# A change to a kernel

A Trainium2 kernel in raw Bass. Each change is traced through the code before it is run; then its result is given, and at the end why.

## The inputs

From the reference program:

~~~python
kernel_name = 'mk_gnn_resnorm_d2_gnn_r8_09f1d0'
~~~

The reference program's inputs, by name, type and shape:

~~~text
x: float32 [12500, 128]
src: int32 [200000]
dst: int32 [200000]
edge_type_8: int32 [200000]
L0_gnn_node_proj_w: float32 [128, 128]
L0_gnn_node_proj_b: float32 [128]
L0_gnn_edge_W: float32 [2, 8, 128, 128]
L0_gnn_edge_b: float32 [2, 8, 128]
L0_gnn_gru_wih: float32 [2, 384, 128]
L0_gnn_gru_whh: float32 [2, 384, 128]
L0_gnn_gru_bih: float32 [2, 384]
L0_gnn_gru_bhh: float32 [2, 384]
L0_gnn_out_w: float32 [128, 128]
L0_gnn_out_b: float32 [128]
L1_gnn_W1: float32 [128, 128]
L1_gnn_R1: float32 [128, 128]
L1_gnn_W2: float32 [128, 128]
L1_gnn_R2: float32 [128, 128]
L1_gnn_W3: float32 [128, 128]
L1_gnn_Wh: float32 [128, 128]
L1_gnn_bh: float32 [128]
~~~

## The kernel

This version passes the check below. Parts that the changes do not touch are left out, as marked.

~~~python
from contextlib import ExitStack
import concourse.bass as bass
from concourse import mybir
# ... lines 4 to 9 stand in the diff
GROUP = 4
WINDOW_LOG2 = 7
WINDOW = 1 << WINDOW_LOG2
SLOTS = 24
HALF = SLOTS // 2
# ... lines 15 to 20 stand in the diff
    nodes, feat = x.shape
    edges = src.shape[0]
    layers, types = edge_w.shape[0], edge_w.shape[1]
    gates = 3
    types_log2 = types.bit_length() - 1
    assert feat == P and types == 1 << types_log2 and types * P == 2 * CHUNK
    full_chunks = nodes // CHUNK
    tail_nodes = nodes - full_chunks * CHUNK
    assert full_chunks % 2 == 0 and 0 < tail_nodes
    chunks = full_chunks + 1
    tail_tiles = -(-tail_nodes // P)
    turns = -(-edges // (P * SLOTS))
    turns += turns % 2
    edge_tiles = turns * SLOTS
    groups = edge_tiles // GROUP
# ... lines 36 to 41 stand in the diff
    conv_tables = [nc.dram_tensor(f"conv_table{u}", (nodes, feat), F32, kind="Internal").ap() for u in range(2)]
    gathered = [t.rearrange("n (t d) -> (n t) d", t=types) for t in type_tables]
    gathered += [conv_tables[0], conv_tables[1], conv_tables[0]]
    state_dram = nc.dram_tensor("state_dram", (P, nodes), F32, kind="Internal").ap()
    x1_dram = nc.dram_tensor("x1_dram", (nodes, feat), F32, kind="Internal").ap()
    with ExitStack() as ctx:
        def sb(name, shape, dt=F32):
            return ctx.enter_context(nc.sbuf_tensor(name, shape, dt))
        def sem(name):
            return ctx.enter_context(nc.semaphore(name))
        sums = sb("sums", [P, 2, sums_width])
        idx = sb("idx", [P, edge_tiles], I32)
        offset = sb("offset", [P, edge_tiles])
        group_rows = sb("group_rows", [P, groups], I32)
        base_row = group_rows[0:1, :]
        window_row = group_rows[32:33, :]
        turn_ends = group_rows[64:65, 0:chunks + 1]
# ... lines 59 to 64 stand in the diff
        window_iota = sb("window_iota", [P, WINDOW])
        proj_wt = sb("proj_wt", [P, P])
        edge_wt = sb("edge_wt", [P, layers, types * P])
        gru_wt = sb("gru_wt", [P, layers, 2, gates * P])
        out_wt = sb("out_wt", [P, P])
        conv_w = sb("conv_w", [P, 6, P])
        proj_bias = sb("proj_bias", [P, 1])
        gate_bias = sb("gate_bias", [P, layers, 2, gates])
        rz_bias = sb("rz_bias", [P, layers, 2])
        bias_rows = sb("bias_rows", [1, 2, P])
        idx_ring = sb("idx_ring", [P, 2, SLOTS], I32)
        stat = sb("stat", [P, TILES, 6])
        moments = sb("moments", [P, TILES, 2])
# ... lines 78 to 88 stand in the diff
        raw_w = nodes_region[:, 0:n_raw * P].rearrange("p (k d) -> p k d", d=P)
        stage_words = blocks * P
        sums_flat = sums[:, :, :].rearrange("p a n -> p (a n)")
        stage_int = sums_flat[:, 0:3 * stage_words].bitcast(I32).rearrange("p (k b e) -> p k b e", k=3, e=P)
        stage_f = sums_flat[:, 3 * stage_words:6 * stage_words].rearrange("p (k b e) -> p k b e", k=3, e=P)
        stage_dst_f, stage_src_f, stage_type_f = stage_f[:, 0], stage_f[:, 1], stage_f[:, 2]
        extremes = sums_flat[:, 6 * stage_words:6 * stage_words + 2 * blocks].rearrange("p (k b) -> p k b", k=2)
# ... lines 96 to 103 left out
        turn_row = row_part(turns)
        before_row = row_part(chunks * turns).rearrange("p (c i) -> p c i", c=chunks)
        chunk_end_row = row_part(chunks)
        end_row = row_part(chunks + 1)
        check_row = row_part(chunks + turns)
        plan_row = row_part(8)
        bank = ctx.enter_context(nc.psum_tensor("bank", [P, 8, 512], F32))
        staged_zero = sem("staged_zero")
        edges_in = sem("edges_in")
        weights_in = sem("weights_in")
        raw_in = sem("raw_in")
        raw_turned = sem("raw_turned")
        raw_used = sem("raw_used")
        ident_zero = sem("ident_zero")
        const_ready = sem("const_ready")
        as_float = sem("as_float")
        turned = sem("turned")
        turn_out = sem("turn_out")
        ext_made = sem("ext_made")
        ext_turned = sem("ext_turned")
        ext_out = sem("ext_out")
        group_step = sem("group_step")
        base_spread = sem("base_spread")
        phase_done = sem("phase_done")
        dinv_ready = sem("dinv_ready")
        group_done = sem("group_done")
        idx_ready = sem("idx_ready")
        onehot_ready = sem("onehot_ready")
        sums_added = sem("sums_added")
        windows_set = sem("windows_set")
        gate_passed = sem("gate_passed")
        row_landed = [sem(f"row_landed_{k}") for k in range(SLOTS)]
# ... lines 136 to 141 left out
        def gate(eng, *waits):
            for semaphore, count in waits:
                eng.wait_ge(semaphore, count)
                eng.sem_inc(gate_passed, 1)
        def width(c):
            return tail_nodes if isinstance(c, int) and c == full_chunks else CHUNK
# ... lines 148 to 150 left out
        def cols(c, n=None):
            return bass.ds(c * CHUNK, width(c) if n is None else n)
        def sweep(eng, stages):
            most = max(lag for _, lag in stages)
# ... lines 155 to 159 left out
            with eng.Fori(first // 2, full_chunks // 2) as pair:
                for u in range(2):
                    for stage, lag in stages:
                        stage(pair * 2 + (u - lag), (u - lag) % 2)
            for s in range(full_chunks, chunks + most):
# ... lines 165 to 167 left out
        def reuse(eng, semaphore, c, depth=1, per=1, more=0):
            if not isinstance(c, int) or c >= depth:
                eng.wait_ge(semaphore, (c - depth) * per + (per if not more else more))
        def move_rows(eng, c, table, buf, load, semaphore):
            if width(c) == CHUNK:
                d = table[bass.ds(c * CHUNK, CHUNK), :].rearrange("(j p) d -> p j d", p=P)
                eng.dma_start(buf if load else d, d if load else buf).then_inc(semaphore, 16)
                return
            for j, at, n in tiles_of(c):
                d = table[c * CHUNK + at:c * CHUNK + at + n, :]
                buf_j = buf[0:n, j, :]
                eng.dma_start(buf_j if load else d, d if load else buf_j).then_inc(semaphore, 16)
        def moves(c, q):
            if isinstance(c, int):
                return sum(1 if width(k) == CHUNK else tail_tiles for k in range(q, c + 1, 2))
# ... lines 183 to 185 left out
        for layer in range(layers):
            raw_blocks += [(edge_w[layer, t], edge_wt[:, layer, t * P:(t + 1) * P]) for t in range(types)]
            for k, w in enumerate((gru_wih, gru_whh)):
                raw_blocks += [(w[layer, g * P:(g + 1) * P, :], gru_wt[:, layer, k, g * P:(g + 1) * P])
                               for g in range(gates)]
        assert len(raw_blocks) == n_raw <= 32
        def raw_bank(k):
            return bank[:, k // 4, (k % 4) * P:(k % 4 + 1) * P]
        last = blocks - 1
        last_full = full_rows - last * P
        assert 0 <= last_full < P and blocks * P >= edge_tiles
        def setup_sync(sp):
            sp.wait_ge(staged_zero, 3)
            for k, a in enumerate((dst, src, edge_type)):
                body = a[0:last * P * P].rearrange("(b p e) -> p b e", p=P, e=P)
                sp.dma_start(stage_int[:, k, 0:last, :], body).then_inc(edges_in, 16)
                if last_full:
                    sp.dma_start(stage_int[0:last_full, k, last, :],
                                 a[last * P * P:full_rows * P].rearrange("(p e) -> p e", e=P)).then_inc(edges_in, 16)
                if rest_edges:
                    sp.dma_start(stage_int[last_full:last_full + 1, k, last, 0:rest_edges],
                                 a[full_rows * P:edges].rearrange("(p e) -> p e", p=1)).then_inc(edges_in, 16)
            for k, (block_in, _) in enumerate(raw_blocks):
                sp.dma_start(raw_w[:, k, :], block_in).then_inc(raw_in, 16)
            for k, w in enumerate(conv_ws):
                sp.dma_start(conv_w[:, k, :], w).then_inc(weights_in, 16)
            sp.dma_start(proj_bias[:, :], proj_b.rearrange("(p a) -> p a", a=1)).then_inc(weights_in, 16)
            for layer in range(layers):
                for k, b in enumerate((gru_bih, gru_bhh)):
                    for g in range(gates):
                        sp.dma_start(gate_bias[:, layer, k, g:g + 1],
                                     b[layer, g * P:(g + 1) * P].rearrange("(p a) -> p a", a=1)).then_inc(weights_in, 16)
            for k, b in enumerate((out_b, bh)):
                sp.dma_start(bias_rows[0:1, k, :], b.rearrange("(a n) -> a n", a=1)).then_inc(weights_in, 16)
        n_edge_loads = 3 * (1 + (last_full > 0) + (rest_edges > 0))
        n_weight_loads = len(conv_ws) + 1 + layers * 2 * gates + 2
        def setup_pool(pool):
            for k, value in enumerate((nodes, 0, 0)):
                pool.memset(stage_int[:, k, last, :], value).then_inc(staged_zero, 1)
            pool.iota(chunk_end_row, [[CHUNK, chunks]], base=CHUNK, channel_multiplier=0,
                      allow_small_or_imprecise_dtypes=True)
            pool.iota(window_iota0[:, :], [[1, WINDOW]], base=0, channel_multiplier=0,
# ... lines 228 to 233 stand in the diff
            pool.affine_select(out=ident[:, :], in_=ident[:, :], compare_op=ALU.not_equal, fill=1.0, base=0,
                               pattern=[[-1, P]], channel_multiplier=1).then_inc(const_ready, 1)
        turn_from = [stage_dst_f, stage_type_f]
        turn_to = [offset, idx]
        def block_tiles(b):
            return min(P, edge_tiles - b * P)
        def setup_vector(dve):
# ... lines 241 to 244 left out
            dve.scalar_tensor_tensor(out=stage_type_f, in0=stage_src_f, scalar=float(types), in1=stage_type_f,
                                     op0=ALU.mult, op1=ALU.add).then_inc(as_float, 1)
# ... lines 247 to 249 left out
            dve.tensor_tensor(rz_bias[:, :, :], gate_bias[:, :, 0, 0:2], gate_bias[:, :, 1, 0:2], ALU.add)
            for n in range(2 * blocks):
                b, k = n // 2, n % 2
                dve.wait_ge(turned, n + 1)
                dve.tensor_copy(turn_to[k][:, b * P:b * P + block_tiles(b)],
                                bank[:, 4 + n % 4, 0:block_tiles(b)]).then_inc(turn_out, 1)
            for n in range(2 * blocks):
                b, k = n // 2, n % 2
                dve.wait_ge(ext_turned, n + 1)
                dve.tensor_copy(ext_row[:, k, b * P:(b + 1) * P], bank[0:1, 4 + n % 4, 0:P]).then_inc(ext_out, 1)
            dve.wait_ge(ext_out, 2 * blocks)
            for k, op in enumerate((ALU.min, ALU.max)):
                dve.tensor_reduce(group_row[:, k, :],
                                  ext_row[:, k, 0:edge_tiles].rearrange("p (g t) -> p g t", t=GROUP),
# ... lines 264 to 268 left out
            dve.tensor_reduce(turn_row, group_row[:, 0, :].rearrange("p (i g) -> p i g", g=TURN_GROUPS),
# ... lines 270 to 278 left out
            dve.tensor_scalar(plan_cell[0:1, 0:1], plan_cell[0:1, 3:4], 1.0, None, ALU.add).then_inc(group_step, 1)
            shape = [1, chunks, turns]
# ... lines 281 to 285 left out
            dve.tensor_reduce(end_row[:, 1:chunks + 1], before_row, AX_X, ALU.add).then_inc(group_step, 1)
            dve.wait_ge(group_step, 11)
            dve.memset(end_row[:, chunks:chunks + 1], float(turns)).then_inc(group_step, 1)
# ... lines 289 to 292 left out
            dve.tensor_tensor(check_row[:, chunks:chunks + turns - 1], turn_row[:, 1:turns],
                              turn_row[:, 0:turns - 1], ALU.subtract).then_inc(group_step, 1)
            dve.tensor_scalar(check_row[:, chunks + turns - 1:chunks + turns], plan_row[:, 0:1], -1.0,
                              float(WINDOW - 1), ALU.mult, ALU.add).then_inc(group_step, 1)
            dve.wait_ge(group_step, 16)
            dve.tensor_scalar(check_row[:, 0:chunks], check_row[:, 0:chunks], -1.0, None,
                              ALU.add).then_inc(group_step, 1)
# ... lines 300 to 305 left out
            by_group = offset[:, :].rearrange("p (g t) -> p g t", t=GROUP)
            dve.tensor_tensor(by_group, by_group,
                              bank[:, 3, 0:groups].rearrange("p (g a) -> p g a", a=1).broadcast_to([P, groups, GROUP]),
                              ALU.subtract).then_inc(group_step, 1)
        def setup_tensor(pe):
# ... lines 311 to 316 left out
            for n in range(2 * blocks):
# ... lines 318 to 320 left out
                pe.transpose(bank[:, 4 + n % 4, 0:P], turn_from[k][:, b, :], ident[:, :]).then_inc(turned, 1)
            pe.wait_ge(ext_made, 2)
            pe.wait_ge(turn_out, 2 * blocks)
            for n in range(2 * blocks):
                b, k = n // 2, n % 2
                if n >= 4:
                    pe.wait_ge(ext_out, n - 3)
                pe.transpose(bank[0:1, 4 + n % 4, 0:P], extremes[:, k, b:b + 1], ident[:, :]).then_inc(ext_turned, 1)
# ... lines 329 to 371 stand in the diff
        def edge_pool(pool, number, rounds):
# ... lines 373 to 406 stand in the diff
                                      ALU.min).then_inc(windows_set, 1)
        def edge_stage(engine, eng, number):
# ... lines 409 to 464 stand in the diff
            if not isinstance(c, int) or c >= 2:
                eng.wait_ge(semaphores[q], (c - q) * 8)
        def store_state(sp, ph, ready, buf):
            def stage(c, q):
                gate(sp, (ph[ready], c + 1))
                sp.dma_start(state_dram[:, cols(c)], buf[:, q, 0:width(c)]).then_inc(ph["state_stored"][q], 16)
            return stage
        def load_state(sp, ph, used):
            def stage(c, q):
                if not isinstance(c, int) or c >= 2:
                    gate(sp, (ph[used], c - 1))
                sp.dma_start(state_in[:, q, 0:width(c)], state_dram[:, cols(c)]).then_inc(ph["state_loaded"][q], 16)
            return stage
        def state_stores_end(sp, ph):
            for u in range(2):
                sp.wait_ge(ph["state_stored"][u], 16 * len(range(u, chunks, 2)))
        def left_free(eng, ph, c, q):
            if not isinstance(c, int) or c >= 2:
                eng.wait_ge(ph["type_made"], (c - 1) * (TILES * 2))
            buffer_stored(eng, ph["state_stored"], c, q)
        def nothing():
            pass
        def project_phase(engine, eng):
            ph = project
            if engine == "sync":
                def load(c, q):
                    if not isinstance(c, int) or c >= 2:
                        gate(eng, (ph["x_turned"], c - 1))
                    move_rows(eng, c, x, node_in[:, q], True, ph["x_in"][q])
                def end():
                    type_rows_end(eng, ph)
                    state_stores_end(eng, ph)
                return [(load, 0), (store_state(eng, ph, "left_ready", left), 1), (type_rows_store(eng, ph, type_tables[0]), 2)], end
            if engine == "tensor":
                def turn(c, q):
                    wait_chunk(eng, ph, c, q)
                    reuse(eng, ph["xt_ready"], c)
                    for j, at, n in tiles_of(c):
                        mm = eng.transpose(bank[:, 2, at:at + n], node_in[0:n, q, j, :], ident[0:n, 0:n])
                    mm.then_inc(ph["x_turned"], 1)
                def proj(c, q):
                    n = width(c)
                    eng.wait_ge(ph["xt_ready"], c + 1)
# ... lines 508 to 521 stand in the diff
                    eng.wait_ge(ph["projected"], c + 1)
# ... lines 523 to 529 stand in the diff
            return [], end
        def gru_tensor(pe, ph, layer):
            def stage(c, q):
                n = width(c)
                reuse(pe, ph["gates_free"], c)
                pe.wait_ge(ph["state_loaded"][q], (c - q) * 8 + 16)
                into = ((2, ((0, 0), (1, 0))), (3, ((0, 1), (1, 1))), (4, ((0, 2),)), (5, ((1, 2),)))
                for b, terms in into:
                    for k, (side, g) in enumerate(terms):
                        moving = state_in[:, q, 0:n] if side else sums[:, 0, cols(c)]
                        mm = pe.matmul(bank[:, b, 0:n], gru_wt[:, layer, side, g * P:(g + 1) * P], moving,
                                       start=(k == 0), stop=(k == len(terms) - 1))
                mm.then_inc(ph["gates_made"], 1)
            return stage
        def gru_scalar_gates(act, ph, layer):
            def stage(c, q):
# ... lines 546 to 548 left out
                for g in range(2):
                    act.activation(tmp[:, g, 0:n], bank[:, 2 + g, 0:n], ACT.Sigmoid,
                                   bias=rz_bias[:, layer, g:g + 1]).then_inc(ph["rz_ready"], 1)
            return stage
        def gru_vector_candidate(dve, ph, layer):
            def stage(c, q):
# ... lines 555 to 557 left out
                dve.scalar_tensor_tensor(out=tmp[:, 2, 0:n], in0=bank[:, 5, 0:n],
                                         scalar=gate_bias[:, layer, 1, 2:3], in1=tmp[:, 0, 0:n],
                                         op0=ALU.add, op1=ALU.mult).then_inc(ph["cand_step"], 1)
                dve.wait_ge(ph["rz_ready"], c * 2 + 2)
                dve.wait_ge(ph["cand_step"], c + 1)
                dve.tensor_tensor(tmp[:, 2, 0:n], tmp[:, 2, 0:n], bank[:, 4, 0:n], ALU.add).then_inc(ph["gates_free"], 1)
            return stage
        def gru_scalar_tanh(act, ph, layer):
            def stage(c, q):
                n = width(c)
                act.wait_ge(ph["gates_free"], c + 1)
                act.activation(tmp[:, 3, 0:n], tmp[:, 2, 0:n], ACT.Tanh,
                               bias=gate_bias[:, layer, 0, 2:3]).then_inc(ph["cand_ready"], 1)
            return stage
        def gru_vector_blend(dve, ph, wait_left):
            def stage(c, q):
# ... lines 574 to 580 left out
                dve.wait_ge(ph["blend_step"], c * 3 + 2)
                dve.tensor_tensor(tmp[:, 2, 0:n], tmp[:, 2, 0:n], tmp[:, 3, 0:n], ALU.add).then_inc(ph["blend_step"], 1)
                dve.wait_ge(ph["blend_step"], c * 3 + 3)
                dve.tensor_scalar(left[:, q, 0:n], tmp[:, 2, 0:n], 0.0, None, ALU.max).then_inc(ph["blended"], 1)
            return stage
        def gru_phase(tag, names):
            ph = phase_sems(tag, ["gates_made", "gates_free", "rz_ready", "cand_step", "cand_ready", "blend_step",
                                  "blended"] + names)
# ... lines 589 to 595 stand in the diff
                def end():
                    type_rows_end(eng, ph)
                    state_stores_end(eng, ph)
# ... lines 599 to 608 stand in the diff
                    eng.tensor_copy(sums[:, 0, cols(c)], zero[:, 0:1].broadcast_to([P, n]))
                def end():
# ... lines 611 to 617 stand in the diff
                n = width(c)
                pe.wait_ge(ph["scaled"], c + 1)
                reuse(pe, ph["table_out"], c)
                if wait_banks:
                    wait_banks(c)
                for j, at, m in tiles_of(c):
                    mm = pe.matmul(bank[0:m, 6, j * P:(j + 1) * P], buf(q)[:, at:at + m], conv_w[:, w, :],
                                   start=True, stop=True)
                mm.then_inc(ph["table_made"], 1)
                reuse(pe, ph["loops_out"], c)
                pe.matmul(bank[:, 7, 0:n], conv_w[:, w, :], buf(q)[:, 0:n], start=True,
                          stop=True).then_inc(ph["loops_made"], 1)
            return stage
        def conv_rows_scalar(act, ph):
            def stage(c, q):
                n = width(c)
                act.wait_ge(ph["table_made"], c + 1)
                if not isinstance(c, int) or c >= 2:
                    act.wait_ge(ph["table_stored"][q], (c - q) * 8)
                for m, j0, j1 in [(P, 0, TILES)] if n == CHUNK else [(m, j, j + 1) for j, _, m in tiles_of(c)]:
                    op = act.copy(wide[0:m, q, j0 * P:j1 * P], bank[0:m, 6, j0 * P:j1 * P])
                op.then_inc(ph["table_out"], 1)
                act.wait_ge(ph["loops_made"], c + 1)
                act.copy(sums[:, 0, cols(c)], bank[:, 7, 0:n]).then_inc(ph["loops_out"], 1)
            return stage
        def conv_rows_store(sp, ph, table):
            def stage(c, q):
                gate(sp, (ph["table_out"], c + 1))
                move_rows(sp, c, table, wide[:, q, 0:CHUNK].rearrange("p (j d) -> p j d", d=P), False,
                          ph["table_stored"][q])
            return stage
        def stores_end(sp, sems):
            for u in range(2):
                sp.wait_ge(sems[u], 16 * moves(chunks - 1, u))
        def norm_vector(dve, ph, b):
            def stage(c, q):
# ... lines 654 to 656 left out
                spans = [(P, 0, TILES)] if width(c) == CHUNK else [(m, j, j + 1) for j, _, m in tiles]
                for m, j0, j1 in spans:
                    r = node_in[0:m, q, j0:j1, :]
                    op = dve.tensor_tensor(r, r, bank[0:m, b, j0 * P:j1 * P].rearrange("p (j d) -> p j d", d=P), ALU.add)
                op.then_inc(ph["norm_step"], 1)
                dve.wait_ge(ph["norm_step"], c * 3 + 1)
                for j, _, m in tiles:
                    op = dve.bn_stats(stat[0:m, j, :], node_in[0:m, q, j, :])
                op.then_inc(ph["norm_step"], 1)
                gate(dve, (ph["norm_step"], c * 3 + 2))
                for j, _, m in tiles:
# ... lines 668 to 674 left out
                for j, _, m in tiles:
# ... lines 676 to 679 left out
        def norm_scalar(act, ph):
            def stage(c, q):
                act.wait_ge(ph["norm_step"], c * 3 + 3)
                for m, j0, j1 in [(P, 0, TILES)] if width(c) == CHUNK else [(m, j, j + 1) for j, _, m in tiles_of(c)]:
# ... lines 684 to 686 left out
        def normed_store(sp, ph, table):
            def stage(c, q):
                gate(sp, (ph["normed"], c + 1))
                move_rows(sp, c, table, node_in[:, q], False, ph["normed_stored"][q])
            return stage
        def load_again(sp, ph, table):
            def stage(c, q):
                if not isinstance(c, int) or c >= 2:
                    turned_too = [(ph["normed_turned"], c - 1)] if ph is update2 else []
                    gate(sp, (ph["normed_stored"][q], (c - q) * 8), *turned_too)
                move_rows(sp, c, table, node_in[:, q], True, ph["x_in"][q])
            return stage
        def out_rows_tensor(pe, ph, b, w, bias, lag_sem, wait_bank=None):
            def stage(c, q):
                pe.wait_ge(lag_sem, c + 1)
                if not isinstance(c, int) or c >= 1:
# ... lines 703 to 705 left out
                for j, at, m in tiles_of(c):
                    pe.matmul(bank[0:m, b, j * P:(j + 1) * P], left[:, q, at:at + m], w, start=True, stop=False)
                    mm = pe.matmul(bank[0:m, b, j * P:(j + 1) * P], ones[0:1, 0:m], bias, start=False, stop=True)
                mm.then_inc(ph["rows_made"], 1)
# ... lines 710 to 713 left out
        pair_sems(update2, "update2", ["x_in", "normed_stored", "table_stored"])
        def scaled_buf(q):
            return wide[:, q, CHUNK:2 * CHUNK]
        def update2_phase(engine, eng):
            ph = update2
            if engine == "sync":
                def end():
# ... lines 721 to 723 left out
                return [(load_state(eng, ph, "blended"), 0), (load_again(eng, ph, x), 0),
                        (normed_store(eng, ph, x1_dram), 1), (store_state(eng, ph, "kept", state_out), 2),
                        (conv_rows_store(eng, ph, conv_tables[0]), 3)], end
            if engine == "tensor":
                def rows_bank(c):
                    if not isinstance(c, int) or c >= 3:
                        eng.wait_ge(ph["table_out"], c - 2)
                def turn(c, q):
                    eng.wait_ge(ph["normed"], c + 1)
                    reuse(eng, ph["kept"], c)
                    if not isinstance(c, int) or c >= 2:
                        eng.wait_ge(ph["loops_out"], c - 1)
                    for j, at, m in tiles_of(c):
                        mm = eng.transpose(bank[:, 7, at:at + m], node_in[0:m, q, j, :], ident[0:m, 0:m])
                    mm.then_inc(ph["normed_turned"], 1)
                def conv_banks(c):
                    later = min(c + 3, chunks) if isinstance(c, int) else c + 3
                    eng.wait_ge(ph["norm_step"], (later - 1) * 3 + 1)
                    later = min(c + 2, chunks) if isinstance(c, int) else c + 2
                    eng.wait_ge(ph["kept"], later)
                return [(gru_tensor(eng, ph, 1), 0),
                        (out_rows_tensor(eng, ph, 6, out_wt[:, :], bias_rows[0:1, 0, :], ph["blended"], rows_bank), 1),
                        (turn, 2), (conv_rows_tensor(eng, ph, 0, scaled_buf, conv_banks), 3)], nothing
            if engine == "scalar":
# ... lines 748 to 750 left out
                def keep(c, q):
                    n = width(c)
                    eng.wait_ge(ph["scaled"], c + 1)
                    buffer_stored(eng, ph["state_stored"], c, q)
                    eng.copy(state_out[:, q, 0:n], bank[:, 7, 0:n]).then_inc(ph["kept"], 1)
                return [(gru_scalar_gates(eng, ph, 1), 0), (gru_scalar_tanh(eng, ph, 1), 0), (dinv, 1),
                        (norm_scalar(eng, ph), 1), (keep, 2), (conv_rows_scalar(eng, ph), 3)], nothing
            if engine == "vector":
                def invert(c, q):
                    eng.reciprocal(sums[:, 1, cols(c)], sums[:, 1, cols(c)]).then_inc(ph["inverted"], 1)
                def scale(c, q):
# ... lines 762 to 765 left out
                    eng.tensor_tensor(scaled_buf(q)[:, 0:n], bank[:, 7, 0:n], sums[:, 1, cols(c)],
                                      ALU.mult).then_inc(ph["scaled"], 1)
                def end():
                    eng.tensor_single_scalar(idx[:, :], idx[:, :], types_log2, ALU.logical_shift_right)
                blend = gru_vector_blend(eng, ph, lambda c, q: reuse(eng, ph["rows_made"], c, 2))
                return [(scale, 2), (gru_vector_candidate(eng, ph, 1), 0), (blend, 0), (norm_vector(eng, ph, 6), 1),
                        (invert, 0)], end
            return [], nothing
        def conv_phase_sems(tag):
            ph = phase_sems(tag, ["root_made", "conv_step", "kept", "scaled", "table_made", "table_out",
                                  "loops_made", "loops_out"])
            return pair_sems(ph, tag, ["table_stored", "state_loaded", "state_stored"])
        convs = [conv_phase_sems("conv1"), conv_phase_sems("conv2")]
        def conv_phase(engine, eng, k):
            ph, root, nxt = convs[k], 2 * k + 1, 2 * k + 2
            keeps = k == 0
            if engine == "sync":
                def end():
# ... lines 784 to 786 left out
                keep = [(store_state(eng, ph, "kept", state_out), 1)] if keeps else []
                return [(load_state(eng, ph, "root_made"), 0)] + keep + [(conv_rows_store(eng, ph, conv_tables[(k + 1) % 2]), 1)], end
            if engine == "tensor":
                def root_term(c, q):
# ... lines 791 to 793 left out
                    eng.matmul(bank[:, 2 + q, 0:n], conv_w[:, root, :], state_in[:, q, 0:n], start=True,
                               stop=True).then_inc(ph["root_made"], 1)
                return [(root_term, 0), (conv_rows_tensor(eng, ph, nxt, lambda q: left[:, q]), 1)], nothing
            if engine == "scalar":
                def keep(c, q):
                    n = width(c)
                    eng.wait_ge(ph["conv_step"], c * 2 + 2)
                    buffer_stored(eng, ph["state_stored"], c, q)
                    eng.activation(state_out[:, q, 0:n], tmp[:, q, 0:n], ACT.Relu).then_inc(ph["kept"], 1)
                return ([(keep, 0)] if keeps else []) + [(conv_rows_scalar(eng, ph), 1)], nothing
            if engine == "vector":
                def end(c, q):
# ... lines 806 to 812 left out
                    eng.tensor_tensor(tmp[:, q, 0:n], tmp[:, q, 0:n], bank[:, 2 + q, 0:n],
                                      ALU.add).then_inc(ph["conv_step"], 1)
                    eng.wait_ge(ph["conv_step"], c * 2 + 2)
                    reuse(eng, ph["loops_made"], c, 2)
                    eng.scalar_tensor_tensor(out=left[:, q, 0:n], in0=tmp[:, q, 0:n], scalar=0.0,
                                             in1=sums[:, 1, cols(c)], op0=ALU.max,
                                             op1=ALU.mult).then_inc(ph["scaled"], 1)
                return [(end, 0)], nothing
            return [], nothing
        final = phase_sems("final", ["conv_out", "rows_made", "norm_step", "rstd_ready", "normed"])
        pair_sems(final, "final", ["x_in", "normed_stored"])
# ... lines 824 to 842 left out
        def following(engine, eng):
            for number, phase in enumerate(phases):
                stages, end = phase(engine, eng)
                if engine == "vector":
                    first_windows(eng)
                    eng.wait_ge(windows_set, number + 1)
# ... lines 849 to 857 left out
        def apart(engine, eng):
            rounds = eng.snap(eng.value_load(plan_cell[0:1, 0:1], min_val=1, max_val=nodes // WINDOW + 2))
            for number, phase in enumerate(phases):
                edge_rounds(engine, eng, number, rounds)
                barrier(eng, engine)
                stages, end = phase(engine, eng)
# ... lines 864 to 868 left out
        def passes(engine, eng):
            stages, end = project_phase(engine, eng)
# ... lines 871 to 873 left out
            if engine == "tensor":
                eng.sem_inc(group_done, TURN_GROUPS)
            if engine == "vector":
                eng.sem_inc(sums_added, 2)
# ... lines 878 to 887 left out
        def _(sp):
            setup_sync(sp)
            barrier(sp, "sync")
            passes("sync", sp)
        @block.gpsimd
        def _(pool):
# ... lines 894 to 897 left out
        def _(act):
            for k, (_, to) in enumerate(raw_blocks):
                act.wait_ge(raw_turned, min(k // 4 * 4 + 4, n_raw))
                act.copy(to, raw_bank(k)).then_inc(raw_used, 1)
# ... lines 902 to 904 left out
        def _(dve):
# ... lines 906 to 909 left out
        def _(pe):
# ... lines 911 to 932 left out
~~~

## The check

Each version is built for the chip and then run in the instruction-level simulator with its race detector on. The run must end, and the outputs must be finite and agree with the reference within bounds. A version can fail by a data race, a semaphore race, a deadlock, NaN or inf, wrong values, a read of memory that it has not written, or a refusal by the build. The simulator fills memory that was never written with NaN and refuses most reads of bytes that still belong to an earlier tile. The race detector takes semaphore waits and drains, with what follows from them, as order. Queue order serves between TensorE's matmuls and transposes, except in the row-tile case below; on another engine it does not order a compute instruction's write after an earlier compute instruction's read, whatever the distance. It also counts as data races, when nothing orders them, two engines on one PSUM bank and 32-partition quadrant, reads included; two matmuls from different row tiles of one tiling mode into one bank and quadrant; and two Pool instructions in which different Q7 cores both read or both write the same 16 partitions, the cores being counted from each operand's start partition. A wait on an engine's compute instruction covers its earlier compute instructions. Most reads of SBUF or PSUM bytes last written under another tensor's name are refused, padding included.

## Change 1, to the kernel above

~~~diff
--- before.py
+++ after.py
@@ -4,6 +4,7 @@
 from concourse.alu_op_type import AluOpType as ALU
 F32 = mybir.dt.float32
 I32 = mybir.dt.int32
+BF16 = mybir.dt.bfloat16
 ACT = mybir.ActivationFunctionType
 AX_X = mybir.AxisListType.X
 P = 128
@@ -15,6 +16,7 @@
 TURN_GROUPS = SLOTS // GROUP
 CHUNK = 512
 TILES = CHUNK // P
+WIDE = TILES
 EPS = 1e-5
 def gnn_kernel(nc, x, src, dst, edge_type, proj_w, proj_b, edge_w, gru_wih, gru_whh, gru_bih,
                gru_bhh, out_w, out_b, w1, r1, w2, r2, w3, wh, bh, out):
@@ -36,6 +38,9 @@
     blocks = -(-edge_tiles // P)
     full_rows = edges // P
     rest_edges = edges - full_rows * P
+    used_tiles = full_rows + (rest_edges > 0)
+    last_groups = max(1, -(-(used_tiles - (turns - 1) * SLOTS) // GROUP))
+    left_out = TURN_GROUPS - last_groups
     sums_width = nodes + WINDOW
     assert groups <= 512
     type_tables = [nc.dram_tensor(f"type_table{u}", (nodes, types * feat), F32, kind="Internal").ap() for u in range(2)]
@@ -59,6 +64,7 @@
         plan_cell = sb("plan_cell", [1, 4], I32)
         ident = sb("ident", [P, P])
         ones = sb("ones", [P, P])
+        ones_bf16 = sb("ones_bf16", [P, P], BF16)
         zero = sb("zero", [P, 1])
         eps = sb("eps", [P, 1])
         window_iota0 = sb("window_iota0", [P, WINDOW])
@@ -78,11 +84,13 @@
         rstd = sb("rstd", [P, TILES])
         rows = sb("rows", [P, SLOTS, feat])
         onehot = sb("onehot", [P, 2, GROUP, WINDOW])
-        nodes_region = sb("nodes_region", [P, (2 + 2 + 4) * CHUNK + 2 * types * P])
+        onehot_bf16 = onehot[:, :, :, :].rearrange("p u t w -> p (u t w)").bitcast(BF16).rearrange(
+            "p (u t w h) -> p u t w h", u=2, t=GROUP, h=2)[:, :, :, :, 1]
+        nodes_region = sb("nodes_region", [P, (2 + 2 + 4) * CHUNK + WIDE * types * P])
         node_in = nodes_region[:, 0:2 * CHUNK].rearrange("p (u j d) -> p u j d", u=2, d=P)
         left = nodes_region[:, 2 * CHUNK:4 * CHUNK].rearrange("p (u n) -> p u n", u=2)
         tmp = nodes_region[:, 4 * CHUNK:8 * CHUNK].rearrange("p (u n) -> p u n", u=4)
-        wide = nodes_region[:, 8 * CHUNK:8 * CHUNK + 2 * types * P].rearrange("p (u n) -> p u n", u=2)
+        wide = nodes_region[:, 8 * CHUNK:8 * CHUNK + WIDE * types * P].rearrange("p (u n) -> p u n", u=WIDE)
         state_in = sb("state_in", [P, 2, CHUNK])
         state_out = sb("state_out", [P, 2, CHUNK])
         n_raw = layers * (types + 2 * gates) + 2
@@ -228,6 +236,7 @@
                       allow_small_or_imprecise_dtypes=True).then_inc(const_ready, 1)
             pool.memset(zero[:, :], 0.0)
             pool.memset(eps[:, :], EPS)
+            pool.memset(ones_bf16[:, :], 1.0)
             pool.memset(ones[:, :], 1.0).then_inc(const_ready, 1)
             pool.memset(ident[:, :], 0.0).then_inc(ident_zero, 1)
             pool.wait_ge(ident_zero, 1)
@@ -329,43 +338,51 @@
             pe.wait_ge(group_step, 2)
             pe.matmul(bank[:, 3, 0:groups], ones[0:1, :], group_row[0:1, 0, :], start=True,
                       stop=True).then_inc(base_spread, 1)
-        def turn_tensor(pe, turn, degrees):
-            for g in range(TURN_GROUPS):
+        def turn_groups(i):
+            if isinstance(i, int) and i == turns - 1:
+                return [(g, 1 + (left_out if g == last_groups - 1 else 0)) for g in range(last_groups)]
+            return [(g, 1) for g in range(TURN_GROUPS)]
+        def turn_tensor(pe, done, i, degrees):
+            turn = pe.snap(pe.to_reg(done * turns + i))
+            fewer = pe.snap(pe.to_reg(done * (turns - 1) + i)) if left_out else turn
+            for g, count in turn_groups(i):
                 pe.wait_ge(onehot_ready, turn * TURN_GROUPS + g + 1)
                 pe.wait_ge(sums_added, turn * TURN_GROUPS + g + 1)
                 if degrees:
                     for t in range(GROUP):
-                        pe.matmul(bank[:, g % 2, WINDOW:2 * WINDOW], ones[:, :], onehot[:, g % 2, t, :],
+                        pe.matmul(bank[:, g % 2, WINDOW:2 * WINDOW], ones_bf16[:, :], onehot_bf16[:, g % 2, t, :],
                                   start=(t == 0), stop=(t == GROUP - 1))
                 for t in range(GROUP):
                     k = g * GROUP + t
-                    pe.wait_ge(row_landed[k], (turn + 1) * 16)
+                    pe.wait_ge(row_landed[k], ((turn if g < last_groups else fewer) + 1) * 16)
                     mm = pe.matmul(bank[:, g % 2, 0:WINDOW], rows[:, k, :], onehot[:, g % 2, t, :],
                                    start=(t == 0), stop=(t == GROUP - 1))
-                mm.then_inc(group_done, 1)
-        def turn_vector(dve, turn, i, degrees):
+                mm.then_inc(group_done, count)
+        def turn_vector(dve, done, i, degrees):
+            turn = dve.snap(dve.to_reg(done * turns + i))
+            in_turn = turn_groups(i)
             planes = 2 if degrees else 1
             starts = [dve.snap(dve.value_load(group_rows[32:33, bass.ds(i * TURN_GROUPS + g, 1)],
-                                              min_val=0, max_val=nodes)) for g in range(TURN_GROUPS)]
-            def make(g):
+                                              min_val=0, max_val=nodes)) for g, _ in in_turn]
+            def make(g, count):
                 dve.wait_ge(group_done, turn * TURN_GROUPS + g + TURN_GROUPS - 1)
                 tiles = offset[:, bass.ds((i * TURN_GROUPS + g) * GROUP, GROUP)]
                 dve.tensor_tensor(
                     onehot[:, g % 2, :, :],
                     tiles.rearrange("p (t a) -> p t a", a=1).broadcast_to([P, GROUP, WINDOW]),
                     window_iota[:, :].rearrange("p (a w) -> p a w", a=1).broadcast_to([P, GROUP, WINDOW]),
-                    ALU.is_equal).then_inc(onehot_ready, 1)
-            def add(g):
+                    ALU.is_equal).then_inc(onehot_ready, count)
+            def add(g, count):
                 dve.wait_ge(group_done, turn * TURN_GROUPS + g + TURN_GROUPS + 1)
                 dve.wait_ge(sums_added, turn * TURN_GROUPS + g + 2)
                 to = sums[:, 0:planes, bass.ds(starts[g], WINDOW)]
                 dve.tensor_tensor(to, to, bank[:, g % 2, 0:planes * WINDOW].rearrange(
-                    "p (a w) -> p a w", a=planes), ALU.add).then_inc(sums_added, 1)
-            for g in range(TURN_GROUPS):
-                make(g)
+                    "p (a w) -> p a w", a=planes), ALU.add).then_inc(sums_added, count)
+            for g, count in in_turn:
+                make(g, count)
                 if g >= 1:
-                    add(g - 1)
-            add(TURN_GROUPS - 1)
+                    add(*in_turn[g - 1])
+            add(*in_turn[-1])
         def first_windows(dve):
             dve.tensor_copy(window_iota[:, :], window_iota0[:, :])
             dve.tensor_scalar(window_row, base_row, float(nodes), None, ALU.min).then_inc(windows_set, 1)
@@ -373,34 +390,42 @@
             def hand(i, h, u):
                 pool.tensor_copy(idx_ring[:, u, h * HALF:(h + 1) * HALF],
                                  idx[:, bass.ds(i * SLOTS + h * HALF, HALF)]).then_inc(idx_ready, 1)
+            def take_turn(r, i, u):
+                turn = pool.snap((rounds * number + r) * turns + i)
+                for g, _ in turn_groups(i):
+                    gate(pool, (group_done, turn * TURN_GROUPS + g + 1))
+                    if g == 0:
+                        hand(i, 0, u)
+                        hand(i, 1, u)
+                    if g % (TURN_GROUPS // 2) == 0:
+                        gate(pool, (idx_ready, turn * 2 + g // (TURN_GROUPS // 2) + 1))
+                    for k in range(g * GROUP, (g + 1) * GROUP):
+                        pool.indirect_dma_start(
+                            rows[:, k, :], None, gathered[number],
+                            bass.IndirectOffsetOnAxis(ap=idx_ring[:, u, k:k + 1], axis=0)).then_inc(row_landed[k], 16)
             with pool.Fori(0, rounds) as r:
-                with pool.Fori(0, turns // 2) as pair:
+                with pool.Fori(0, turns // 2 - 1) as pair:
                     for u in range(2):
-                        turn = pool.snap((rounds * number + r) * turns + pair * 2 + u)
-                        for g in range(TURN_GROUPS):
-                            gate(pool, (group_done, turn * TURN_GROUPS + g + 1))
-                            if g == 0:
-                                hand(pair * 2 + u, 0, u)
-                                hand(pair * 2 + u, 1, u)
-                            if g % (TURN_GROUPS // 2) == 0:
-                                gate(pool, (idx_ready, turn * 2 + g // (TURN_GROUPS // 2) + 1))
-                            for k in range(g * GROUP, (g + 1) * GROUP):
-                                pool.indirect_dma_start(
-                                    rows[:, k, :], None, gathered[number],
-                                    bass.IndirectOffsetOnAxis(ap=idx_ring[:, u, k:k + 1], axis=0)).then_inc(row_landed[k], 16)
+                        take_turn(r, pair * 2 + u, u)
+                for u in range(2):
+                    take_turn(r, turns - 2 + u, u)
         def edge_rounds(engine, eng, number, rounds):
             if engine == "pool":
                 edge_pool(eng, number, rounds)
             elif engine == "tensor":
                 with eng.Fori(0, rounds) as r:
-                    with eng.Fori(0, turns) as i:
-                        turn_tensor(eng, eng.snap((rounds * number + r) * turns + i), number == 0)
+                    done = eng.snap(rounds * number + r)
+                    with eng.Fori(0, turns - 1) as i:
+                        turn_tensor(eng, done, i, number == 0)
+                    turn_tensor(eng, done, turns - 1, number == 0)
             elif engine == "vector":
                 first_windows(eng)
                 with eng.Fori(0, rounds) as r:
                     gate(eng, (windows_set, rounds * number + r + number + 1))
-                    with eng.Fori(0, turns) as i:
-                        turn_vector(eng, eng.snap((rounds * number + r) * turns + i), i, number == 0)
+                    done = eng.snap(rounds * number + r)
+                    with eng.Fori(0, turns - 1) as i:
+                        turn_vector(eng, done, i, number == 0)
+                    turn_vector(eng, done, turns - 1, number == 0)
                     eng.wait_ge(onehot_ready, (rounds * number + r) * (turns * TURN_GROUPS) + turns * TURN_GROUPS)
                     eng.tensor_scalar(window_iota[:, :], window_iota[:, :], float(WINDOW), None, ALU.add)
                     eng.tensor_scalar(window_row, window_row, float(WINDOW), float(nodes), ALU.add,
@@ -409,56 +434,61 @@
             def stage(c, q):
                 def load(k):
                     return eng.snap(eng.value_load(group_rows[64:65, bass.ds(k, 1)], min_val=0, max_val=turns))
-                until = load(c + 1)
-                with eng.Fori(load(c), until) as i:
-                    turn = eng.snap(number * turns + i)
-                    if engine == "tensor":
-                        turn_tensor(eng, turn, number == 0)
-                    else:
-                        turn_vector(eng, turn, i, number == 0)
+                run = turn_tensor if engine == "tensor" else turn_vector
+                if isinstance(c, int) and c == full_chunks:
+                    until, start = turns, load(c)
+                    with eng.If_lt(eng.to_reg(start), turns - 1):
+                        with eng.Fori(start, turns - 1) as i:
+                            run(eng, number, i, number == 0)
+                    run(eng, number, turns - 1, number == 0)
+                else:
+                    until = load(c + 1)
+                    with eng.Fori(load(c), until) as i:
+                        run(eng, number, i, number == 0)
                 eng.wait_ge(sums_added, (number * turns + until) * TURN_GROUPS + 2)
             return stage
         def phase_sems(tag, names):
             return {name: sem(f"{tag}_{name}") for name in names}
-        def type_rows_tensor(pe, ph, layer):
+        def type_bank(j, half, pairs):
+            return (6 if pairs == 1 or j % 2 else 4) + half
+        def type_rows_tensor(pe, ph, layer, pairs):
             def stage(c, q):
                 pe.wait_ge(ph["left_ready"], c + 1)
                 for j, at, n in tiles_of(c):
                     for h, copied in enumerate((ph["type_out_v"], ph["type_out_s"])):
-                        if j >= 1 or not isinstance(c, int) or c >= 1:
-                            pe.wait_ge(copied, c * TILES + j)
-                        pe.matmul(bank[0:n, 6 + h, :], left[:, q, at:at + n], edge_wt[:, layer, h * CHUNK:(h + 1) * CHUNK],
+                        if j >= pairs or not isinstance(c, int) or c >= 1:
+                            pe.wait_ge(copied, c * TILES + (j - pairs + 1))
+                        pe.matmul(bank[0:n, type_bank(j, h, pairs), :], left[:, q, at:at + n], edge_wt[:, layer, h * CHUNK:(h + 1) * CHUNK],
                                   start=True, stop=True).then_inc(ph["type_made"], 1)
             return stage
-        def type_rows_copy(eng, ph, half):
+        def type_rows_copy(eng, ph, half, pairs):
             def stage(c, q):
                 for j, at, n in tiles_of(c):
-                    u = j % 2
                     eng.wait_ge(ph["type_made"], (c * TILES + j) * 2 + half + 1)
-                    if j >= 2 or not isinstance(c, int) or c >= 1:
-                        eng.wait_ge(ph["type_stored"][u], (c * 2 + j // 2) * 16)
+                    if not isinstance(c, int) or c >= 1:
+                        eng.wait_ge(ph["type_stored"][j], c * 16)
                     copy = eng.copy if half else eng.tensor_copy
-                    copy(wide[0:n, u, half * CHUNK:(half + 1) * CHUNK],
-                         bank[0:n, 6 + half, :]).then_inc(ph["type_out_s"] if half else ph["type_out_v"], 1)
+                    copy(wide[0:n, j, half * CHUNK:(half + 1) * CHUNK],
+                         bank[0:n, type_bank(j, half, pairs), :]).then_inc(ph["type_out_s"] if half else ph["type_out_v"], 1)
             return stage
         def type_rows_store(sp, ph, table):
             def stage(c, q):
                 for j, at, n in tiles_of(c):
                     gate(sp, (ph["type_out_v"], c * TILES + j + 1), (ph["type_out_s"], c * TILES + j + 1))
                     sp.dma_start(table[bass.ds(c * CHUNK + at, n), :],
-                                 wide[0:n, j % 2, :]).then_inc(ph["type_stored"][j % 2], 16)
+                                 wide[0:n, j, :]).then_inc(ph["type_stored"][j], 16)
             return stage
         def type_rows_end(sp, ph):
-            for u in range(2):
-                stored = full_chunks * 2 + len([j for j in range(tail_tiles) if j % 2 == u])
-                sp.wait_ge(ph["type_stored"][u], 16 * stored)
+            for j in range(WIDE):
+                sp.wait_ge(ph["type_stored"][j], 16 * (full_chunks + (j < tail_tiles)))
         project = phase_sems("project", ["x_turned", "xt_ready", "projected", "left_ready", "type_made",
                                          "type_out_v", "type_out_s"])
-        def pair_sems(ph, tag, names):
+        def pair_sems(ph, tag, names, parts=2):
             for name in names:
-                ph[name] = [sem(f"{tag}_{name}{u}") for u in range(2)]
+                ph[name] = [sem(f"{tag}_{name}{u}") for u in range(parts)]
             return ph
-        pair_sems(project, "project", ["x_in", "type_stored", "state_stored"])
+        pair_sems(project, "project", ["x_in", "state_stored"])
+        pair_sems(project, "project", ["type_stored"], WIDE)
         def wait_chunk(eng, ph, c, q):
             eng.wait_ge(ph["x_in"][q], 16 * moves(c, q) if isinstance(c, int) else (c - q) * 8 + 16)
         def buffer_stored(eng, semaphores, c, q):
@@ -508,14 +538,14 @@
                     reuse(eng, ph["left_ready"], c)
                     eng.matmul(bank[:, 3, 0:n], proj_wt[:, :], tmp[:, q, 0:n], start=True,
                                stop=True).then_inc(ph["projected"], 1)
-                return [(turn, 0), (proj, 1), (type_rows_tensor(eng, ph, 0), 2)], nothing
+                return [(turn, 0), (proj, 1), (type_rows_tensor(eng, ph, 0, 2), 2)], nothing
             if engine == "vector":
                 def keep(c, q):
                     n = width(c)
                     eng.wait_ge(ph["x_turned"], c + 1)
                     reuse(eng, ph["projected"], c, 2)
                     eng.tensor_copy(tmp[:, q, 0:n], bank[:, 2, 0:n]).then_inc(ph["xt_ready"], 1)
-                return [(keep, 0), (type_rows_copy(eng, ph, 0), 2)], nothing
+                return [(keep, 0), (type_rows_copy(eng, ph, 0, 2), 2)], nothing
             if engine == "scalar":
                 def relu(c, q):
                     n = width(c)
@@ -523,7 +553,7 @@
                     left_free(eng, ph, c, q)
                     eng.activation(left[:, q, 0:n], bank[:, 3, 0:n], ACT.Relu,
                                    bias=proj_bias[:, 0:1]).then_inc(ph["left_ready"], 1)
-                return [(relu, 1), (type_rows_copy(eng, ph, 1), 2)], nothing
+                return [(relu, 1), (type_rows_copy(eng, ph, 1, 2), 2)], nothing
             def end():
                 eng.memset(sums[:, 0, :], 0.0)
                 eng.memset(sums[:, 1, :], 1.0)
@@ -589,7 +619,7 @@
             ph["left_ready"] = ph["blended"]
             return pair_sems(ph, tag, ["state_loaded", "state_stored"])
         update1 = gru_phase("update1", ["type_made", "type_out_v", "type_out_s"])
-        pair_sems(update1, "update1", ["type_stored"])
+        pair_sems(update1, "update1", ["type_stored"], WIDE)
         def update1_phase(engine, eng):
             ph = update1
             if engine == "sync":
@@ -599,10 +629,10 @@
                 return [(load_state(eng, ph, "blended"), 0), (store_state(eng, ph, "blended", left), 1),
                         (type_rows_store(eng, ph, type_tables[1]), 1)], end
             if engine == "tensor":
-                return [(gru_tensor(eng, ph, 0), 0), (type_rows_tensor(eng, ph, 1), 1)], nothing
+                return [(gru_tensor(eng, ph, 0), 0), (type_rows_tensor(eng, ph, 1, 1), 1)], nothing
             if engine == "scalar":
                 return [(gru_scalar_gates(eng, ph, 0), 0), (gru_scalar_tanh(eng, ph, 0), 0),
-                        (type_rows_copy(eng, ph, 1), 1)], nothing
+                        (type_rows_copy(eng, ph, 1, 1), 1)], nothing
             if engine == "vector":
                 def clear(c, q):
                     n = width(c)
@@ -611,7 +641,7 @@
                     eng.memset(sums[:, 0, nodes:sums_width], 0.0)
                 return [(gru_vector_candidate(eng, ph, 0), 0),
                         (gru_vector_blend(eng, ph, lambda c, q: left_free(eng, ph, c, q)), 0),
-                        (type_rows_copy(eng, ph, 0), 1), (clear, 0)], end
+                        (type_rows_copy(eng, ph, 0, 1), 1), (clear, 0)], end
             return [], nothing
         def conv_rows_tensor(pe, ph, w, buf, wait_banks=None):
             def stage(c, q):
~~~

### Trace

1. The hunks, in order.
- `BF16`, `WIDE = TILES` (4): constants.
- `used_tiles`, `last_groups`, `left_out`: the number of groups in the last turn.
- `ones_bf16`: new SBUF tensor, memset on Pool in setup.
- `onehot_bf16`: stride-2 bf16 view of `onehot`. `wide` grows from 2 to 4 slots of 1024 words.
- `turn_groups`, `turn_tensor`, `turn_vector`: shortened last turn. The last group increments `group_done`, `onehot_ready` and `sums_added` by `count`. The `row_landed` wait uses `fewer`. The degree matmul becomes bf16.
- `edge_pool`, `edge_rounds`, `edge_stage`: last turns peeled off the loops, with a new `If_lt`.
- `type_bank`, `type_rows_*`: banks 4/5 and 6/7 alternate in project, and `type_stored` becomes four semaphores.
- Callers pass `pairs` 2 (project) or 1 (update1).

2. Space. `types * P == 2 * CHUNK`, so `wide` grows by 2 × 1024 × 4 = 8192 bytes, and `ones_bf16` adds 256. The total is not formed here. Semaphores grow by 2 + 2.

3. Is the bf16 operand legal and right? `onehot` holds fp32 0.0 or 1.0. The pattern 0x3F800000 has upper half 0x3F80, which is bf16 1.0, and `h=1` selects that half at byte offset 2. The Trainium skill, "SBUF — State Buffer", requires an operand to start at a multiple of its element size, and 2 bytes meets that for bf16. Dim 0 remains the partition and the later step is 2 elements. The view keeps the name `onehot`, and `make` writes those bytes before `pe.wait_ge(onehot_ready, ...)` passes. Products of 1.0 accumulate in fp32 PSUM, so degree counts are exact. Both operands are bf16.

4. Who writes `ones_bf16` before the read? `pool.memset(ones_bf16[:, :], 1.0)` comes before `pool.memset(ones...).then_inc(const_ready, 1)`, and a wait on that instruction covers earlier ones. The neighbouring memsets write other tensors, so none of them shares bytes with this one. The TensorE wait on `const_ready` is in left-out lines. The first read comes after the setup barrier.

5. Counts in the last turn. Let L = `last_groups` and T = turn. For g < L−1 the increments are 1, and group L−1 adds 1 + (6−L), so each turn still totals 6.
- `make(L-1)` takes `onehot_ready` from 6T+L−1 to 6T+6. TensorE waits for 6T+L, which only that increment meets.
- `group_done` starts at 6. Before the last group it is 6+6T+L−1, and afterwards 6T+12. `add(L-1)` waits for 6T+(L−1)+7 = 6T+L+6, which is met only by the jump.
- `sums_added` starts at 2 and ends the turn at 6T+8. The stage end waits for `(number*turns+until)*6+2` with `until = turns`, which is 6(T+1)+2 and matches.

6. The turn after a short one, T+1. Is bank or slot parity broken when L is odd?
- Pool at g=0 gates on `group_done` ≥ 6T+7. For L−1 ≥ 1 this can pass before the jump, once group 0 of turn T is done, which is the reader of rows 0 to 3. For g ≥ L, the value 6T+7+g needs the jump. Rows of those groups were last read in turn T−1, which earlier counts cover.
- `make(0)` waits for 6T+11. For L=6 that is five groups done. For L<6 the value before the jump is at most 6T+10, so it waits for the whole short turn, and `onehot` slot 0 is free.
- TensorE at g=0 waits for `sums_added` ≥ 6T+7. With L=5 the value before the jump is 2+6T+4 = 6T+6, so it needs `add(4)`, the reader of bank 0. Smaller L also needs the jump. Bank 0 is protected for every L.

7. `row_landed`. Slots of groups g ≥ L are gathered `turns−1` times per pass. At pass `done`, turn i, their count is `done*(turns-1)+i+1`, which is `fewer+1`. Slots with g < L use `turn+1`. With done=1 and i=0, a skipped slot has turns−1 earlier landings and waits for 16·turns, which is correct. Each slot has one DMA in flight per semaphore.

8. `idx_ready` and `idx_ring`. Both `hand` calls still run at g=0 and add 2 per turn. The gate at g=3 is skipped when L ≤ 3, and then half 1 of the ring is written but unread. The next rewrite of that half, two turns later, follows the gate `turn*2+1` of turn T+1, which equals 2T+3 and covers that copy. Gathers reading slot u finished before `group_done` allowed the rewrite. The loop covers turns 0 to turns−3, and the peel covers turns−2 and turns−1 with u = 0, 1, so parity is kept.

9. Are real edges dropped? The tiles of the last turn run from (turns−1)·24, and L·4 ≥ `used_tiles` minus that start. Skipped tiles hold only padding with destination `nodes`. If the whole last turn is padding, `max(1, ...)` keeps one group.

10. `edge_stage` at the tail chunk. `end_row[chunks]` is memset to `turns`, so the old `until` was `turns`. Could `start` equal `turns`, so that turn `turns−1` runs twice? That would need an earlier chunk to have taken it with six groups, while Pool gathers only L. The lines forming `before_row` and `turn_ends` are left out and the edge data is unknown, so the printed lines show no such case. If `start = turns−1`, `If_lt` skips the empty loop and one turn runs.

11. Type rows in project, `pairs=2`. The banks for j = 0..3 are 4+h, 6+h, 4+h, 6+h. Project otherwise uses banks 2 and 3, and setup's use of 4 to 7 ends at the barrier.
- Global tile n = 4c+j waits for `copied` ≥ n−1, meaning tiles up to n−2 are copied, and n−2 is the last user of that bank.
- c=0: j=0 and j=1 have no wait, and j=2 waits for 1.
- c=1, j=0 waits for 3, the copy of tile 2 from bank 4+h.
- VectorE reads 4 and 6, ScalarE 5 and 7, so the two never share a bank.
- With `pairs=1` the bank is 6+h and the wait is 4c+j, so the GRU's banks 4 and 5 stay untouched.

12. `wide` slot j. The copy waits for `type_stored[j]` ≥ 16c, the stores of chunks 0 to c−1 from that slot. The end waits for 16·(`full_chunks` + (j < `tail_tiles`)), which equals the number of stores. In `conv_rows_scalar` and `scaled_buf`, `wide[:, q]` with q in {0, 1} keeps the 1024-word slot size. `raw_w` needs 30 × 128 = 3840 words of a larger region. `left_free` depends on `type_made`, still 8 per chunk.

13. Weighing. No fault follows from the printed lines. The riskiest new access is the TensorE write to bank 0 at the start of the turn after a short one. `pe.wait_ge(sums_added, turn * TURN_GROUPS + g + 1)` closes it together with `then_inc(sums_added, count)`. What remains open is the SBUF total of step 2, the value of `start` in step 10, and the extra registers from the new snaps. The forecast is a pass.

Verdict before the run: it passes the check (chance of passing: 66 in 100).

### Result

The version failed with a data race.

~~~text
RaceCondition: Single-core race (core 0)
WRITE(idx) without proper synchronization with prior op READ(idx) which is Pool instruction #3406, but this WRITE is only synchronized with Pool instructions through #3405.
Prior Instruction I-2629 :  PL TensorCopy out=[dt.int32@idx_ring_set+36:[[48, 128], [1, 12]]] in=[dt.int32@idx_set+1572:[[1584, 128], [1, 12]]]  update:S[idx_ready]++1
Current Instruction I-11942 : DVE TensorScalarPtr out=[dt.int32@idx_set:[[1584, 128], [1, 1584]]] in=[dt.int32@idx_set:[[1584, 128], [1, 1584]], 3] op0=AluOpType.logical_shift_right reverse0=False op1=AluOpType.bypass reverse1=False apply_transpose=False is_tensor_scalar_addr=False is_scalar_tensor_tensor=False is_tensor_tensor_scan=False negate_second_output=False 
~~~

## Trying a fix

The message names VectorE's in-place shift of all of `idx`, in the `end` of `update2_phase`, against Pool #3406, a `hand` copy reading 12 columns at 1572; the writer is ordered only after #3405. 1584 / 24 gives 66 turns, so 1572 is half 1 of the last turn. `take_turn` hands both halves at g=0, whose gate counts only `turn * 2 + 1`. The `turn * 2 + 2` gate stands at g=3, which the peeled turn omits when `last_groups` is at most 3. Then no gather, `row_landed`, `group_done` or add carries the second copy's completion to VectorE. Step 8 checked only the ring's rewrite, not this source read. The turn's last gate must count both copies. Waiting there serves every later write of `idx` and leaves the number of gates unchanged.

~~~diff
--- before.py
+++ after.py
@@ -399,5 +399,6 @@
                         hand(i, 1, u)
                     if g % (TURN_GROUPS // 2) == 0:
-                        gate(pool, (idx_ready, turn * 2 + g // (TURN_GROUPS // 2) + 1))
+                        copies = 2 if len(turn_groups(i)) <= g + TURN_GROUPS // 2 else 1
+                        gate(pool, (idx_ready, turn * 2 + copies))
                     for k in range(g * GROUP, (g + 1) * GROUP):
                         pool.indirect_dma_start(
~~~

A full turn still waits for `turn * 2 + 1` at g=0 and `turn * 2 + 2` at g=3. A turn of at most three groups waits for `turn * 2 + 2` at g=0, after both copies were issued, so it cannot deadlock. Its gathers follow that wait, and their landings reach VectorE through `group_done`. No memory or semaphore is added. The remaining risk is a second fault in the conv phases, which the stopped run may not have reached. Chance of passing: 88 in 100.

The patched version passed the check.

The run confirms that counting both copies at the short turn's only `idx_ready` gate removes the race, and shows no later fault; the patched version was not run on a chip. The patch cures the fault. In a short turn of at most three groups the first gathers are now issued only after the second copy has completed too. A wait on `idx_ready` before the shift in `update2_phase`'s `end` would be another place, with a count covering the last turn.

## Why change 1 failed

The rule comes from the check and the message: a compute instruction's write must be ordered after every earlier read of those bytes by another engine's compute instruction, by semaphore waits or drains, with what follows from them. Queue order serves between TensorE's matmuls and transposes, except in the row-tile case; it does not order VectorE's shift after Pool's copy.

In the passing kernel every turn reached g = 3. The gate there covered the second copy, and the order passed through the later gathers to VectorE. The definition of `barrier` and parts of `following` and `apart` are left out, so it is the message that shows that no wait there covers the short turn's second copy.

By the code only the checker objects. The copied half feeds no gather and is rewritten before its next use (not run on a chip).

The trace in hindsight. Step 8 went wrong. It saw that "The gate at g=3 is skipped when L ≤ 3, and then half 1 of the ring is written but unread", then checked only the next rewrite of `idx_ring`. That arithmetic, 2T+3, is right. The step assumed that the gate guarded only the copy's destination, but the gate also ordered the copy's read of `idx`. No step looked for writers of `idx`, although `eng.tensor_single_scalar(idx[:, :], idx[:, :], types_log2, ALU.logical_shift_right)` is printed in `update2_phase`. The edge count is printed, 200000, and gives L = 1, so the finding would have applied, in the case L ≤ 3 that the step had already opened. Step 13's "No fault follows from the printed lines" does not hold for L ≤ 3, and its list of open points leaves that case out. The counts of steps 5 to 7 hold on recount, and the run of the patched version showed no second fault.

To carry over. When a loop's last trip is shortened and skips a wait while the instruction it waited for still runs, check both operands of that instruction. List the later writers of its source as well as the users of its destination, and find the wait that now orders each.
